# A change to a kernel

A Trainium2 kernel in raw Bass. Each change is traced through the code before it is run; then its result is given, and at the end why.

## The inputs

The reference program's inputs, by name, type and shape:

~~~text
L0_attn_x: float32 [1, 4096, 256]
L0_attn_W_kqv: float32 [256, 768]
L0_ffn_gate_weight: float32 [64, 256]
L0_ffn_e_bias: float32 [64]
L0_ffn_w1: float32 [64, 128, 256]
L0_ffn_w2: float32 [64, 256, 128]
L0_ffn_w3: float32 [64, 128, 256]
L0_ffn_shared_gate: float32 [256, 256]
L0_ffn_shared_up: float32 [256, 256]
L0_ffn_shared_down: float32 [256, 256]
L0_c: float32 [1, 256]
L0_wmod: float32 [256, 1536]
L1_attn_w_q: float32 [16, 16, 16]
L1_attn_w_k: float32 [16, 16, 16]
L1_attn_w_v: float32 [16, 16, 16]
L1_ffn_Wq: float32 [256, 512]
L1_ffn_Wk: float32 [256, 512]
L1_ffn_Wv: float32 [256, 512]
L1_ffn_Wqa: float32 [256, 64]
L1_ffn_Wqb: float32 [64, 512]
L1_ffn_Wka: float32 [256, 64]
L1_ffn_Wkb: float32 [64, 512]
L1_ffn_Wg1a: float32 [256, 16]
L1_ffn_Wg1b: float32 [16, 512]
L1_ffn_bg1: float32 [512]
L1_ffn_Wg2a: float32 [256, 16]
L1_ffn_Wg2b: float32 [16, 512]
L1_ffn_bg2: float32 [512]
L1_ffn_We: float32 [256, 4]
L1_ffn_Wga: float32 [256, 64]
L1_ffn_Wgb: float32 [64, 512]
L1_ffn_norm_w: float32 [64]
L1_ffn_Wo: float32 [512, 256]
L1_c: float32 [1, 256]
L1_wmod: float32 [256, 1536]
~~~

## The kernel

This version passes the check below. Parts that the changes do not touch are left out, as marked.

~~~python
from contextlib import ExitStack, contextmanager
import concourse.bass as bass
from concourse import mybir
P = 128
T = 4096
D = 256
KD = D // P
NT = T // P
CH = 512
NC = T // CH
TC = CH // P
LN_EPS = 1e-5
# ... lines 13 to 21 left out
E = 64
F = 128
FS = 256
CAP = 256
TOPK = 8
NGRP, GE, TOPG = 8, 8, 4
ROUTE_SCALE = 2.5
SLOTS = E * CAP
PAY = D + E
TAKEN = -1e30
SPARE = P
CLEAR_ROWS = 8
@contextmanager
def fresh_semaphores(nc, prefix):
    taken = []
    def sem(name):
        taken.append(nc.alloc_semaphore(prefix + name))
        return taken[-1]
    yield sem
    nc.clear_and_free_semaphores(taken)
    nc.all_engine_barrier()
def hold(eng, semaphore, value, passed):
    eng.wait_ge(semaphore, value)
    eng.sem_inc(passed, 1)
def modulation(nc, mod, ident, identb, c_in, w_in):
    with ExitStack() as ctx:
        sb = lambda n, s, d=F32: ctx.enter_context(nc.sbuf_tensor("mod_" + n, s, d))
        sem = ctx.enter_context(fresh_semaphores(nc, "mod_"))
# ... lines 50 to 60 left out
        c_loaded, w_loaded, c_exped, ones_set, id_clear, wide_ready, mod_summed, dve_step, ident_set = (
            sem(n) for n in ("c_loaded", "w_loaded", "c_exped", "ones_set", "id_clear", "wide_ready", "mod_summed",
# ... lines 63 to 127 left out
NG = H0 // HG
NPR = HG // 2
# ... lines 130 to 136 left out
def norm_chunk(dve, step, passed, base, x, stats, aggr, rstd, h, scale, shift, order=lambda ap: ap, out=None):
# ... lines 138 to 140 left out
    hold(dve, step, base + 1, passed)
# ... lines 142 to 156 left out
    dve.tensor_tensor(h[:, :, :] if out is None else out, order(h[:, :, :]), order(wide(shift)),
# ... lines 158 to 171 left out
def project_heads(nc, xres, mod, ident, x_in, w_in, q_laid, k_laid, v_aug, k_aux, q_aux):
    with ExitStack() as ctx:
        sb = lambda n, s, d=F32: ctx.enter_context(nc.sbuf_tensor("proj_" + n, s, d))
        pb = lambda n, s, d=F32: ctx.enter_context(nc.psum_tensor("proj_" + n, s, d))
        sem = ctx.enter_context(fresh_semaphores(nc, "proj_"))
# ... lines 177 to 185 left out
        w_loaded, aux_set = sem("w_loaded"), sem("aux_set")
        x_loaded = [sem(f"x_loaded{i}") for i in range(2)]
        norm_step, hT_summed, hT_copied, dve_passed, sp_passed = (
            sem(n) for n in ("norm_step", "hT_summed", "hT_copied", "dve_passed", "sp_passed"))
        qk_summed, qk_high, qk_parts, v_set, v_summed, v_copied = (
            sem(n) for n in ("qk_summed", "qk_high", "qk_parts", "v_set", "v_summed", "v_copied"))
        parts_stored = [sem(f"parts_stored{b}") for b in range(4)]
        v_stored = [sem(f"v_stored{i}") for i in range(2)]
        NB = 4
        cols = [D, D + P, 0, P]
        with nc.Block() as block:
            @block.sync
            def _(sp):
# ... lines 199 to 207 left out
                with sp.Fori(0, NC) as c:
                    for b in range(NB):
                        laid = q_laid if b < 2 else k_laid
                        hold(sp, qk_parts, NB * (c + 1) + b + 1, sp_passed)
# ... lines 212 to 311 left out
KB = T // CH
UNITS = KB * TC * NPR
AHEAD = 16
# ... lines 315 to 318 left out
assert UNITS == 2 * NT and AHEAD % 2 == 0 and (NG * EXPS + 1) % EB == 0 and ROWS == P // 4
def bank_of(g, n):
    return (EXPS * g + n) % EB
class Chain:
    def __init__(self, eng, semaphore, base=0, passed=None, always=False):
        self.eng, self.semaphore, self.base, self.n, self.passed, self.always = eng, semaphore, base, 0, passed, always
    def __call__(self, ins, held=False):
# ... lines 326 to 328 left out
        if self.passed is not None and (held or self.always):
            self.eng.sem_inc(self.passed, 1)
class Routing:
    def __init__(self, keep):
# ... lines 333 to 346 left out
        self.best, self.mask, self.maskb = sb("best", [P, TC, TOPK]), sb("mask", [P, TC, E]), sb("maskb", [P, TC, E], BF16)
        self.wsum, self.ranks = sb("wsum", [P, TC]), sb("ranks", [P, 2, TC, E])
        self.key8, self.none8 = sb("key8", [P, TC, TOPK]), sb("none8", [P, TC, TOPK])
        self.now = sb("now", [P, TC, TOPK], I32)
# ... lines 351 to 368 left out
    link(last, held=True)
# ... lines 370 to 416 left out
    link(last, held=True)
# ... lines 418 to 429 left out
    weights = r.pay[:, :, D:D + E]
    base, pos, fits = r.biased, r.picked, r.open
    link(eng.tensor_scalar(r.wsum[:, :], r.wsum[:, :], ROUTE_SCALE, None, ALU.mult))
    eng.tensor_tensor(weights, weights, r.wsum[:, :].unsqueeze(2).to_broadcast([P, TC, E]), ALU.mult)
    link(eng.tensor_tensor(base[:, 1, :], in_tiles[:, 0, :], r.taken[:, :], ALU.add))
    eng.tensor_tensor(pos[:, 0, :], ahead_here[:, 0, :], r.taken[:, :], ALU.add)
    for n in range(2, TC):
        link(eng.tensor_tensor(base[:, n, :], in_tiles[:, n - 1, :], base[:, n - 1, :], ALU.add))
    eng.tensor_tensor(r.taken[:, :], in_tiles[:, TC - 1, :], base[:, TC - 1, :], ALU.add)
    link(eng.tensor_tensor(pos[:, 1:TC, :], ahead_here[:, 1:TC, :], base[:, 1:TC, :], ALU.add))
    link(eng.tensor_scalar(fits[:, :, :], pos[:, :, :], float(CAP), None, ALU.is_lt))
    eng.tensor_tensor(fits[:, :, :], fits[:, :, :], r.mask[:, :, :], ALU.mult)
    link(eng.tensor_tensor(pos[:, :, :], pos[:, :, :], every_tile(r.first_row[:, :]), ALU.add))
    return eng.tensor_tensor(pos[:, :, :], pos[:, :, :], fits[:, :, :], ALU.mult)
def chosen_slots(dve, link, r):
    for n in range(TC):
        last = dve.max(out=r.key8[:, n, :], in_=r.picked[:, n, :])
    link(last)
    link(dve.tensor_scalar(r.none8[:, :, :], r.key8[:, :, :], 0.0, None, ALU.is_equal))
# ... lines 449 to 460 stand in the diff
    pool.memset(r.onesb[:, :], 1.0).then_inc(const_set, 1)
    pool.memset(r.taken[:, :], 0.0).then_inc(const_set, 1)
    pool.memset(r.power[:, :], -0.5).then_inc(const_set, 1)
    pool.memset(r.eps[:, :], LN_EPS).then_inc(const_set, 1)
    pool.wait_ge(const_set, 6)
    pool.affine_select(out=r.below[:, :, :], in_=r.below[:, :, :], compare_op=ALU.is_ge, fill=1.0, base=0,
                       pattern=[[-1, NGRP], [1, NGRP]], channel_multiplier=0).then_inc(const_set, 1)
    pool.affine_select(out=r.prior[:, :], in_=r.prior[:, :], compare_op=ALU.is_ge, fill=1.0, base=0,
                       pattern=[[-1, P]], channel_multiplier=1).then_inc(const_set, 1)
    pool.iota(r.first_row[:, :], pattern=[[CAP, E]], base=1, channel_multiplier=0,
              allow_small_or_imprecise_dtypes=True).then_inc(const_set, 1)
    pool.iota(r.spare[:, :], pattern=[[0, 1]], base=SLOTS + 1, channel_multiplier=1,
              allow_small_or_imprecise_dtypes=True).then_inc(const_set, 1)
ROUTE_CONSTANTS = 10
EXTRA = ((0, 4), (0, 6), (0, 20), (0, 22), (1, 6), (2, 6))
HEADS, TURN, LOGITS, RANKS = 0, 2, 4, 5
EXP_TILE = 9
STATS_AT, SIGMOID_AT, EXTREMES_AT, ORDER_AT, PICK_AT, MASK_AT, WSUM_AT, SLOTS_AT = (
    (0, 13), (1, 11), (1, 13), (1, 14), (1, 22), (1, 23), (2, 7), (2, 16))
assert len(EXTRA) % 2 == 0
def unit_at(k):
    return AHEAD + 2 * k + 1
def extras_ahead(g, u):
    return sum(1 for xg, xk in EXTRA if xg < g or xg == g and unit_at(xk) < u)
def unit_place(c, g, d, u):
# ... lines 486 to 489 left out
    place = UNITS * (NG * c + g + d) + u
# ... lines 491 to 493 left out
def extra_place(c, i):
    g, k = EXTRA[i]
    return UNITS * (NG * c + g + 1) + unit_at(k) + 1 + len(EXTRA) * (c - 1) + i
# ... lines 497 to 499 left out
SENT = 16 * TC * TOPK
def bias_attention(nc, q_laid, k_laid, m_rows, v_aug, x_rows, y_rows, hT_rows, xres, mod, ident, r, slots, w_router, e_bias):
    with ExitStack() as ctx:
        sb = lambda n, s, d=F32: ctx.enter_context(nc.sbuf_tensor("attn_" + n, s, d))
        pb = lambda n, s, d=F32: ctx.enter_context(nc.psum_tensor("attn_" + n, s, d))
        sem = ctx.enter_context(fresh_semaphores(nc, "attn_"))
        keys = [sb(f"keys{i}", [P, NPR, T], F32R) for i in range(2)]
        quer = [sb(f"quer{g}", [P, NPR, CH], F32R) for g in range(NG)]
        vals = sb("vals", [P, NT, HG * VW])
        probs = [sb(f"probs{i}", [P, HG, CH]) for i in range(2)]
        zeros = sb("zeros", [P, PAY])
        mpart = [sb(f"mpart{i}", [P, KB, TC * HG]) for i in range(2)]
        mmax, mrows, mturned = sb("mmax", [P, TC * HG]), sb("mrows", [P, ROWS], F32R), sb("mturned", [P, ROWS])
        ps_max = [pb(f"ps_max{i}", [P, 2, CH]) for i in range(2)]
        ps_exp = [pb(f"ps_exp{i}", [P, CH]) for i in range(EB)]
        ps_out = pb("ps_out", [P, CH])
        half = lambda h: slice(h * HALF, h * HALF + KROWS)
        k_loaded = [[sem(f"k_loaded{i}{b}") for b in range(4)] for i in range(2)]
        q_loaded = [sem(f"q_loaded{g}") for g in range(NG)]
        v_loaded = [sem(f"v_loaded{b}") for b in range(4)]
        unit_summed, unit_read, max_ready, high_ready, low_ready, rows_turned, rows_stored, rows_loaded = (
            sem(n) for n in ("unit_summed", "unit_read", "max_ready", "high_ready", "low_ready", "rows_turned",
                             "rows_stored", "rows_loaded"))
        score_ready, exp_done, pv_done, o_copied, sp_passed, pool_passed, dve_passed = (
# ... lines 524 to 532 stand in the diff
        with nc.Block() as block:
            @block.sync
            def _(sp):
                def load_keys(g, b):
                    i, n = g % 2, slice(b * QUART * P, (b + 1) * QUART * P)
                    for h in range(2):
                        src = k_laid[g * HG + h:(g + 1) * HG:2, :, n].rearrange("a r n -> r a n")
                        at = h * HALF
                        sp.dma_start(keys[i][at:at + LAID, :, n].bitcast(F32), src).then_inc(k_loaded[i][b], 16)
                        sp.dma_start(keys[i][at + LAID:at + KROWS, :, n].bitcast(F32),
                                     src[AUX:AUX + HD0]).then_inc(k_loaded[i][b], 16)
                def load_queries(c, g):
                    n = bass.ds(c * CH, CH)
                    for h in range(2):
                        src = q_laid[g * HG + h:(g + 1) * HG:2, :, n].rearrange("a r n -> r a n")
                        at = h * HALF
                        sp.dma_start(quer[g][at:at + AUX + HD0, :, :].bitcast(F32),
                                     src[0:AUX + HD0]).then_inc(q_loaded[g], 16)
                        sp.dma_start(quer[g][at + AUX + HD0:at + KROWS, :, :].bitcast(F32),
                                     src[AUX:LAID]).then_inc(q_loaded[g], 16)
                def load_vals(g, b):
                    sp.dma_start(vals[:, b * QUART:(b + 1) * QUART, :],
                                 v_aug[g, :, b * QUART:(b + 1) * QUART, :]).then_inc(v_loaded[b], 16)
                def set_rows(s, g):
                    hold(sp, rows_turned, s + 1, sp_passed)
                    sp.dma_start(m_rows.rearrange("(ct b i) -> b ct i", b=4, i=P // 4),
                                 mturned[:, :]).then_inc(rows_stored, 16)
                    hold(sp, rows_stored, 16 * (s + 1), sp_passed)
                    for h in range(2):
                        rows = m_rows.rearrange("(h r q) -> h r q", h=2, q=CH)[h]
                        at = slice(h * HALF + BIAS, h * HALF + AUX)
                        sp.dma_start(quer[g][at, :, :].bitcast(F32),
                                     rows.unsqueeze(1).to_broadcast([AUX - BIAS, NPR, CH])).then_inc(rows_loaded, 16)
                def step(c, g, last):
                    s = NG * c + g
                    for b in range(4):
                        if b == 3 and not (last and g == NG - 1):
                            set_rows(s + 1, (g + 1) % NG)
                        if not (last and g >= NG - 2):
                            hold(sp, score_ready, EXPS * s + HG * (b + 1) * QUART, sp_passed)
                            load_keys((g + 2) % NG, b)
                        if not (last and g == NG - 1):
                            hold(sp, pv_done, 2 * (NT * s + (b + 1) * QUART + 2), sp_passed)
                            load_vals((g + 1) % NG, b)
                    if not last:
                        hold(sp, score_ready, EXPS * (s + 1), sp_passed)
                        load_queries(c + 1, g)
                load_queries(0, 0)
# ... lines 581 to 592 stand in the diff
                    for g in range(NG):
                        step(c, g, False)
                for g in range(NG):
                    step(NC - 1, g, True)
            @block.gpsimd
            def _(pool):
                pool.memset(zeros[:, :], 0.0).then_inc(zeros_set, 1)
                routing_constants(pool, r, const_set)
                pool.wait_ge(zeros_set, 1)
                pool.dma_start(r.wr[:, :, :], w_router.rearrange("(k p) n -> p k n", p=P)).then_inc(w_loaded, 16)
                pool.dma_start(r.bias[:, :], e_bias.partition_broadcast(P)).then_inc(w_loaded, 16)
                step_rows = P * CLEAR_ROWS
                for b in range(SLOTS // step_rows):
                    pool.wait_ge(unit_read, 2 + UNITS + 16 * (b + 1))
                    pool.dma_start(x_rows[b * step_rows:(b + 1) * step_rows, :].rearrange("(p r) d -> p r d", p=P),
                                   zeros[:, :].unsqueeze(1).to_broadcast([P, CLEAR_ROWS, PAY])).then_inc(cleared, 16)
                pool.dma_start(y_rows[SLOTS:SLOTS + SPARE, :], zeros[:, 0:D]).then_inc(cleared, 16)
                pool.wait_ge(cleared, 16 * (SLOTS // step_rows + 1))
                pool.wait_ge(w_loaded, 32)
                def route(c):
                    link = Chain(pool, pool_step, POOL_LINKS * (c - 1), pool_passed, always=True)
                    rows = xres[:, bass.ds((c - 1) * TC, TC), :]
                    hold(pool, unit_read, read(c, HEADS + 1), pool_passed)
                    link(pool.tensor_tensor(r.heads(), r.heads(), every_tile(mod[:, GA, :]), ALU.mult))
                    pool.tensor_tensor(r.heads(), rows, r.heads(), ALU.add).then_inc(x_added, 1)
                    hold(pool, x_added, c, pool_passed)
                    pool.tensor_copy(rows, r.heads())
                    hold(pool, stats_set, c, pool_passed)
                    link(inverse_deviation(pool, link, r))
                    normalised_rows(pool, link, r, lambda j: r.heads()[:, j, :], mod).then_inc(pay_set, 1)
                    hold(pool, unit_read, read(c, TURN + 1), pool_passed)
                    pool.dma_start(hT_rows[:, :, bass.ds((c - 1) * CH, CH)], r.turned()).then_inc(h_stored, 16)
                    hold(pool, h_stored, 16 * c, pool_passed)
                    hold(pool, scored, c, pool_passed)
                    open_groups(pool, link, r).then_inc(opened, 1)
                    hold(pool, mask_set, c, pool_passed)
                    pool.tensor_tensor(r.pay[:, :, D:D + E], r.scores[:, :, :], r.mask[:, :, :],
                                       ALU.mult).then_inc(weighted, 1)
                    hold(pool, wsum_set, c, pool_passed)
# ... lines 632 to 639 stand in the diff
            @block.scalar
            def _(act):
                def exps(s, g, k):
                    act.wait_ge(pv_done, 2 * (NT * s + k + 1))
                    for j in range(HG):
                        n = HG * k + j
                        act.wait_ge(score_ready, EXPS * s + n + 1)
                        act.activation(probs[k % 2][:, j, :], ps_exp[bank_of(g, n)][:, :], ACT.Exp).then_inc(exp_done, 1)
                def copy_o(s, g):
                    act.wait_ge(pv_done, 2 * (NT * (s + 1) + 2))
                    act.activation(r.o[g][:, :], ps_out[:, :], ACT.Copy).then_inc(o_copied, 1)
                def router_exp(c):
                    act.wait_ge(unit_read, read(c, LOGITS))
                    act.activation(r.scores[:, :, :], r.scores[:, :, :], ACT.Exp, scale=-1.0).then_inc(r_exped, 1)
                def step(c, g, first):
                    s = NG * c + g
                    exps(s, g, 0)
                    if not (first and g == 0):
                        if not first and g == 1:
                            act.wait_ge(unit_summed, summed(c, HEADS + 1))
                        copy_o(s - 1, (g - 1) % NG)
                    for k in range(1, NT):
                        exps(s, g, k)
                        if not first and (g, k) == (1, EXP_TILE):
# ... lines 664 to 671 left out
            def _(dve):
# ... lines 673 to 685 left out
                def turn(s, first):
                    dve.wait_ge(low_ready, s + 1)
                    if not first:
# ... lines 689 to 695 left out
                def statistics(c, link):
                    hold(dve, x_added, c, dve_passed)
# ... lines 698 to 705 left out
                def sigmoid(c, link):
                    dve.wait_ge(r_exped, c)
# ... lines 708 to 713 left out
                def pick(c, link):
                    hold(dve, opened, c, dve_passed)
                    best_experts(dve, link, r)
                def mask(c, link):
                    expert_mask(dve, r).then_inc(mask_set, 1)
# ... lines 719 to 722 left out
                def sums(c, link):
                    dve.wait_ge(weighted, c)
                    weight_sums(dve, link, r).then_inc(wsum_set, 1)
                def set_slots(c, link):
                    hold(dve, pos_set, c, dve_passed)
                    chosen_slots(dve, link, r).then_inc(slots_set, 1)
                def pieces(c, g, u, link):
                    if (g, u) in (((xg, unit_at(xk))) for xg, xk in EXTRA):
                        i = [(xg, unit_at(xk)) for xg, xk in EXTRA].index((g, u))
                        if i < TURN:
                            heads(c, i, link)
                        elif i < LOGITS:
                            copy_h(c, i - TURN)
                        elif i == LOGITS:
                            logits(c)
                        else:
                            ranks(c, link)
                    for (at_g, at_k), piece in ((STATS_AT, statistics), (SIGMOID_AT, sigmoid), (EXTREMES_AT, extremes),
                                                (ORDER_AT, order), (PICK_AT, pick), (MASK_AT, mask), (WSUM_AT, sums),
# ... lines 742 to 751 stand in the diff
                        buffer = (u + (extras_ahead((g + d - 1) % NG, u) if link is not None else 0)) % 2
                        dve.wait_ge(unit_summed, place + 1)
                        dve.tensor_reduce(mpart[i][:, kb, TC * pair + tile::TC * NPR], ps_max[buffer][:, :, :], AX,
                                          ALU.max).then_inc(unit_read, 1)
# ... lines 756 to 766 stand in the diff
                units(0, 0, 0, behind=False)
                for g in range(NG):
# ... lines 769 to 777 stand in the diff
                maxima(STEPS - 1, 1, unit_place(NC - 1, NG - 2, 1, UNITS - 1))
                high_part(STEPS - 1)
                low_part(STEPS - 1)
                turn(STEPS - 1, False)
            @block.tensor
            def _(pe):
                pe.sem_inc(unit_read, 2)
                pe.sem_inc(pv_done, 4)
                pe.sem_inc(exp_done, 2)
                def unit_half(c, g, d, u, h):
                    at = g + d
                    kb, row = divmod(u, TC * NPR)
                    tile, pair = divmod(row, NPR)
                    if u == 0:
                        pe.wait_ge(q_loaded[at % NG], LQ * (c + at // NG + 1))
                    if row == 0 and kb % 2 == 0:
                        pe.wait_ge(k_loaded[at % 2][kb // 2], LK * (2 * (c + at // NG) + at % NG // 2 + 1))
                    place = unit_place(c, g, d, u)
                    buffer = (u + extras_ahead((at - 1) % NG, u)) % 2 if not isinstance(place, int) else place % 2
                    pe.wait_ge(unit_read, place + 1)
# ... lines 798 to 826 left out
                def extra(c, i):
# ... lines 828 to 835 left out
                    elif i < LOGITS:
# ... lines 837 to 840 left out
                    elif i == LOGITS:
# ... lines 842 to 846 left out
                    else:
                        pe.wait_ge(mask_set, c)
# ... lines 849 to 851 left out
                def step(c, g, first=False, left=2, routing=True):
                    before = (c + (g - 1) // NG, (g - 1) % NG)
                    for k in range(NT):
                        u = AHEAD + 2 * k
                        d = 1 if u < UNITS else 2
                        ahead = left >= d
                        u %= UNITS
                        for q in range(2):
# ... lines 860 to 867 left out
                            elif not first:
# ... lines 869 to 873 left out
                for u in range(UNITS):
                    unit(0, 0, 0, u)
                for u in range(AHEAD):
                    unit(0, 0, 1, u)
                for g in range(NG):
                    step(0, g, first=g == 0, routing=False)
# ... lines 880 to 900 left out
        for i in range(BIAS):
            part = rounded(rest)
            k_aux[h, i] = part
            rest = rest - part
    q_aux[:, 0:BIAS] = 1
    return k_aux, q_aux
def shared_expert(nc, xres, mod, ident, hT_rows, x_rows, r, slots, w_gate, w_up, w_down):
    with ExitStack() as ctx:
        sb = lambda n, s, d=F32: ctx.enter_context(nc.sbuf_tensor("disp_" + n, s, d))
        pb = lambda n, s, d=F32: ctx.enter_context(nc.psum_tensor("disp_" + n, s, d))
        sem = ctx.enter_context(fresh_semaphores(nc, "disp_"))
        KF = FS // P
        HB = 3
        last_c = NC - 1
        wg, wu, wd = sb("wg", [P, KD, FS]), sb("wu", [P, KD, FS]), sb("wd", [P, KF, D])
        hs = [sb(f"hs{i}", [P, KD, CH]) for i in range(HB)]
        gate, actT = sb("gate", [P, KF, CH]), sb("actT", [P, KF, CH])
        part = [sb(f"part{m}", [P, 2, D]) for m in range(2)]
        psA = [pb(f"psA{j}", [P, CH]) for j in range(TC)]
        psG, psU = ([pb(f"{n}{b}", [P, CH]) for b in range(KF)] for n in ("psG", "psU"))
# ... lines 921 to 931 stand in the diff
            @block.sync
            def _(sp):
                def load_h(c):
                    sp.dma_start(hs[c % HB][:, :, :], hT_rows[:, :, c * CH:(c + 1) * CH]).then_inc(h_loaded[c % HB], 16)
                load_h(0)
                for w, src in ((wg, w_gate), (wu, w_up), (wd, w_down)):
                    sp.dma_start(w[:, :, :], src.rearrange("(k p) n -> p k n", p=P)).then_inc(w_loaded, 16)
                for c in range(1, HB):
                    load_h(c)
                for c in range(HB, last_c):
                    sp.wait_ge(gu_summed, KF * (c - HB + 1))
                    load_h(c)
            @block.gpsimd
            def _(pool):
                link = Chain(pool, pool_step)
                pool.wait_ge(stats_set, 1)
                inverse_deviation(pool, link, r).then_inc(rstd_set, 1)
# ... lines 949 to 955 stand in the diff
                    act.wait_ge(act_done, KF * c)
                    for b in range(KF):
                        act.wait_ge(gu_summed, KF * c + b + 1)
                        act.activation(gate[:, b, :], psG[b][:, :], ACT.Silu).then_inc(gated, 1)
                gates(0)
                for k in range(KD):
                    act.wait_ge(h_turned, k + 1)
                    act.activation(r.turned()[:, k, :], psA[k][:, :], ACT.Copy).then_inc(h_copied, 1)
                act.wait_ge(r_summed, 1)
                act.activation(r.scores[:, :, :].rearrange("p n e -> p (n e)"), psR[:, 0:TC * E], ACT.Exp,
                               scale=-1.0).then_inc(r_exped, 1)
                for c in range(1, NC):
                    gates(c)
            @block.vector
            def _(dve):
                link = Chain(dve, dve_step)
                def multiply(c):
                    if c:
                        dve.wait_ge(down_summed, 2 * c)
                    for b in range(KF):
                        dve.wait_ge(gated, KF * c + b + 1)
                        dve.tensor_tensor(actT[:, b, :], psU[b][:, :], gate[:, b, :], ALU.mult).then_inc(act_done, 1)
                def add_shared(c):
                    for m in range(2):
                        rows = xres[:, c * TC + 2 * m:c * TC + 2 * m + 2, :]
                        dve.wait_ge(down_summed, 2 * c + m + 1)
# ... lines 982 to 997 left out
                dve.wait_ge(r_exped, 1)
# ... lines 999 to 1004 left out
                expert_mask(dve, r).then_inc(mask_set, 1)
                dve.wait_ge(mask_set, 1)
                link(dve.tensor_tensor(r.pay[:, :, D:D + E], r.scores[:, :, :], r.mask[:, :, :], ALU.mult))
                link(weight_sums(dve, link, r))
                dve.wait_ge(rank_summed, 1)
# ... lines 1010 to 1012 left out
                chosen_slots(dve, link, r).then_inc(slots_set, 1)
# ... lines 1014 to 1020 left out
            def _(pe):
                def gate_up(c):
# ... lines 1023 to 1025 left out
                    for b in range(KF):
                        if c:
                            pe.wait_ge(act_done, KF * (c - 1) + b + 1)
# ... lines 1029 to 1032 left out
                        mm.then_inc(gu_summed, 1)
                def down(c):
                    pe.wait_ge(act_done, KF * (c + 1))
                    for m in range(2):
# ... lines 1037 to 1043 left out
                        mm.then_inc(down_summed, 1)
# ... lines 1045 to 1055 left out
                pe.wait_ge(h_copied, KD)
# ... lines 1057 to 1060 left out
                mm.then_inc(r_summed, 1)
                gate_up(1)
                down(0)
                pe.wait_ge(mask_set, 1)
                pe.matmul(psA[3][:, 0:TC * E], r.prior[:, :], r.maskb[:, :, :], start=True, stop=True)
                pe.matmul(psA[3][:, TC * E:2 * TC * E], r.onesb[:, :], r.maskb[:, :, :], start=True,
                          stop=True).then_inc(rank_summed, 1)
# ... lines 1068 to 1071 left out
def experts(nc, ident, x_rows, y_rows, w13, w2t):
    with ExitStack() as ctx:
        sb = lambda n, s, d=F32: ctx.enter_context(nc.sbuf_tensor("exp_" + n, s, d))
        pb = lambda n, s, d=F32: ctx.enter_context(nc.psum_tensor("exp_" + n, s, d))
        sem = ctx.enter_context(fresh_semaphores(nc, "exp_"))
# ... lines 1077 to 1089 left out
        w13_loaded, w2_loaded, x_loaded, y_stored = (
            [sem(f"{n}{i}") for i in range(2)] for n in ("w13_loaded", "w2_loaded", "x_loaded", "y_stored"))
        (sp_passed, dve_passed, xT_summed, xT_copied, h_summed, gated, h_done, y_summed, y_copied, w_picked) = (
            sem(n) for n in ("sp_passed", "dve_passed", "xT_summed", "xT_copied", "h_summed", "gated", "h_done",
                             "y_summed", "y_copied", "w_picked"))
        def run(eng, turn, first, last):
            turn(0, 0, 0)
            turn(1, 0, 1)
            first(0, 0, 0)
            with eng.Fori(0, E // 2 - 1) as t:
                turn(2 * t + 2, t + 1, 0)
                first(2 * t + 1, t, 1)
                last(2 * t, t, 0)
                turn(2 * t + 3, t + 1, 1)
                first(2 * t + 2, t + 1, 0)
                last(2 * t + 1, t, 1)
            first(E - 1, E // 2 - 1, 1)
            last(E - 2, E // 2 - 1, 0)
            last(E - 1, E // 2 - 1, 1)
        with nc.Block() as block:
            @block.sync
            def _(sp):
# ... lines 1112 to 1116 left out
                def load_x(e, i):
                    sp.dma_start(x[i][:, :, :], x_rows[bass.ds(e * CAP, CAP), :].rearrange("(c p) d -> p c d", p=P)
                                 ).then_inc(x_loaded[i], 16)
                def iteration(e, i):
                    more = lambda d: not isinstance(e, int) or e + d < E
                    if more(4):
                        hold(sp, xT_summed, e + 3, sp_passed)
                        hold(sp, w_picked, e + 3, sp_passed)
                        load_x(e + 4, i)
                    if more(3):
                        hold(sp, h_summed, e + 2, sp_passed)
                        load_w13(e + 3, 1 - i)
                    if more(2):
                        hold(sp, y_summed, CT * (e + 1), sp_passed)
                        load_w2(e + 2, i)
                    hold(sp, y_copied, CT * (e + 2), sp_passed)
# ... lines 1133 to 1152 left out
            def _(act):
# ... lines 1154 to 1158 left out
                def silu(e, t, i):
# ... lines 1160 to 1162 left out
                    act.activation(gate[i][:, :], psH[i][:, :], ACT.Silu).then_inc(gated, 1)
                run(act, copy_x, silu, lambda e, t, i: None)
            @block.vector
            def _(dve):
# ... lines 1167 to 1173 left out
                def multiply(e, t, i):
                    dve.wait_ge(gated, e + 1)
# ... lines 1176 to 1199 left out
            def _(pe):
# ... lines 1201 to 1208 left out
                def first(e, t, i):
# ... lines 1210 to 1224 left out
                run(pe, turn, first, last)
# ... lines 1226 to 1231 left out
def rope_attention(nc, xres, slots, y_rows, mod_before, mod, ident, w_blocks, cos_t, sin_t):
    with ExitStack() as ctx:
        sb = lambda n, s, d=F32: ctx.enter_context(nc.sbuf_tensor("ra_" + n, s, d))
        pb = lambda n, s, d=F32: ctx.enter_context(nc.psum_tensor("ra_" + n, s, d))
        sem = ctx.enter_context(fresh_semaphores(nc, "ra_"))
# ... lines 1237 to 1240 left out
        rows, total = ([sb(f"{n}{i}", s) for i in range(2)] for n, s in (("rows", [P, TOPK, D]), ("total", [P, D])))
# ... lines 1242 to 1256 left out
        w_loaded, t_loaded = sem("w_loaded"), sem("t_loaded")
        gathered = [sem(f"gathered{i}") for i in range(2)]
        (rows_read, sum_step, norm_step, hT_summed, hT_copied, ab_summed, ab_read, rot_step, v_summed, v_copied) = (
            sem(n) for n in ("rows_read", "sum_step", "norm_step", "hT_summed", "hT_copied", "ab_summed", "ab_read",
                             "rot_step", "v_summed", "v_copied"))
        (mask_step, s_summed, s_copied, s_masked, top_ready, exped, t_turned, t_copied, o_summed, o_read, step) = (
            sem(n) for n in ("mask_step", "s_summed", "s_copied", "s_masked", "top_ready", "exped", "t_turned",
# ... lines 1264 to 1266 left out
        before = lambda s: sum(blocks(n) for n in range(s))
        plain = lambda s: before(s) - s
        following = lambda s: s // TC + 1 if s // TC + 1 < NC else None
        with nc.Block() as block:
# ... lines 1271 to 1279 left out
            def _(pool):
# ... lines 1281 to 1285 left out
                for n in range(NT):
                    if n >= 2:
                        pool.wait_ge(rows_read, n - 1)
                    for k in range(TOPK):
# ... lines 1290 to 1294 left out
            def _(pe):
# ... lines 1296 to 1319 left out
                def scores(s):
                    if s % TC == 0:
                        pe.wait_ge(rot_step, NAB * (s // TC + 1))
                    for b in range(blocks(s)):
                        g = before(s) + b
                        if g >= 2:
# ... lines 1326 to 1328 left out
                            elif g - 2 == before(s) - 1:
                                pe.wait_ge(s_masked, s)
                            elif blocks(s - 1) == 1:
# ... lines 1332 to 1355 left out
                def tile(s):
# ... lines 1357 to 1364 left out
                    for b in range(nb):
# ... lines 1366 to 1368 left out
                        if c is not None and j == 2:
                            if b == 0:
                                turn_h(c)
                            elif b <= NAB:
                                heads(c, b - 1)
                        if c is not None and j == 3 and b == 0:
                            values(c)
                    if c is not None and j == 2:
# ... lines 1377 to 1387 left out
            def _(act):
# ... lines 1389 to 1418 left out
                for s in range(NT):
# ... lines 1420 to 1422 left out
                    if c is not None and j == 1:
# ... lines 1424 to 1426 left out
                    if c is not None and j == 2:
                        copy_h(c)
                    if c is not None and j == 3:
                        copy_v(c)
            @block.vector
            def _(dve):
                link = Chain(dve, step)
                summing = Chain(dve, sum_step)
                def sum_rows(n):
                    dve.wait_ge(gathered[n % 2], 16 * TOPK * (n // 2 + 1))
# ... lines 1437 to 1512 left out
                def tile(s):
# ... lines 1514 to 1518 left out
                    if c is not None and j == 1:
                        statistics(c)
                    if c is not None and j == 2:
# ... lines 1522 to 1524 left out
                    for b in range(nb):
                        if b and b + 1 < nb:
                            copy_probs(s, b + 1)
                        if c is not None and j == 2 and 1 <= b <= NAB:
                            rotate(c, b - 1)
                    if c is not None and j == 2:
# ... lines 1531 to 1554 left out
def rope_weights(w_q, w_k, w_v):
# ... lines 1556 to 1558 left out
    for m, (w, cols) in enumerate(((w_q, None), (w_q, swap), (w_k, None), (w_k, swap), (w_v, None))):
        for h in range(H1):
            b, r = divmod(h, H1 // KD)
            to = r if cols is None else cols[h] % (H1 // KD)
# ... lines 1563 to 1576 left out
def low_rank(nc, xres, mod, ident, hT_d, low_d, m2_d, emT_d, emask, erw, tri, cen, w_low, w_e):
    with ExitStack() as ctx:
        sb = lambda n, s, d=F32: ctx.enter_context(nc.sbuf_tensor("low_" + n, s, d))
        pb = lambda n, s, d=F32: ctx.enter_context(nc.psum_tensor("low_" + n, s, d))
        sem = ctx.enter_context(fresh_semaphores(nc, "low_"))
# ... lines 1582 to 1595 left out
        w_loaded = sem("w_loaded")
        hT_stored, low_stored, m2_stored, mask_stored = (
            [sem(f"{n}{i}") for i in range(2)] for n in ("hT_stored", "low_stored", "m2_stored", "mask_stored"))
        (norm_step, dve_passed, sp_passed, hT_summed, hT_copied, low_summed, low_copied, e_summed, e_copied, tri_step,
         centered, exped, step, turned, tcopied, same_summed, same_masked) = (
            sem(n) for n in ("norm_step", "dve_passed", "sp_passed", "hT_summed", "hT_copied", "low_summed",
                             "low_copied", "e_summed", "e_copied", "tri_step", "centered", "exped", "step", "turned",
                             "tcopied", "same_summed", "same_masked"))
        with nc.Block() as block:
            @block.sync
            def _(sp):
                sp.dma_start(w[:, :, :, :], w_low).then_inc(w_loaded, 16)
                sp.dma_start(we[:, :, :], w_e.rearrange("(k p) n -> p k n", p=P)).then_inc(w_loaded, 16)
                with sp.Fori(0, NC // 2) as t:
                    for i in range(2):
                        c = 2 * t + i
                        hold(sp, hT_copied, KD * (c + 1), sp_passed)
                        sp.dma_start(hT_d[:, :, bass.ds(c * CH, CH)], hT[i][:, :, :]).then_inc(hT_stored[i], 16)
                        hold(sp, low_copied, 2 * (c + 1), sp_passed)
# ... lines 1615 to 1659 left out
            def _(dve):
                with dve.Fori(0, NC // 2) as t:
                    for i in range(2):
                        c = 2 * t + i
                        hold(dve, hT_summed, KD * c, dve_passed)
# ... lines 1665 to 1730 left out
def linear_attention(nc, xres, mod, ident, hT_d, low_d, m2_d, emT_d, emask, erw, tri, cen, w_qkv, w_up, biases, norm_w, w_o, out):
    with ExitStack() as ctx:
        sb = lambda n, s, d=F32: ctx.enter_context(nc.sbuf_tensor("gla_" + n, s, d))
        pb = lambda n, s, d=F32: ctx.enter_context(nc.psum_tensor("gla_" + n, s, d))
        sem = ctx.enter_context(fresh_semaphores(nc, "gla_"))
# ... lines 1736 to 1760 left out
        sq, on = sb("sq", [P, HL, DK]), sb("on", [P, HL, DK])
# ... lines 1762 to 1771 left out
        w_loaded = sem("w_loaded")
        loaded = [sem(f"loaded{i}") for i in range(2)]
        stored = [sem(f"stored{i}") for i in range(2)]
        (sp_passed, pool_passed, const_set, halves_step, projected, biased, gate_copied, lz_step, ls_ready, k_centered,
# ... lines 1776 to 1778 left out
         on_ready, o_turned, o_copied, y_summed, y_read, wo_set, y_ready) = (
            sem(n) for n in (
                "sp_passed pool_passed const_set halves_step projected biased gate_copied lz_step ls_ready k_centered "
# ... lines 1782 to 1784 left out
                "o_read on_ready o_turned o_copied y_summed y_read wo_set y_ready").split())
# ... lines 1786 to 1798 left out
        with nc.Block() as block:
            @block.sync
            def _(sp):
# ... lines 1802 to 1814 left out
                def store(tile):
                    m, _, i = tile
                    hold(sp, y_ready, m + 1, sp_passed)
                    sp.dma_start(out[bass.ds(m * P, P), :], ob[i][:, :]).then_inc(stored[i], 16)
                def iteration(nxt, cur, prv):
                    if nxt is not None and not (isinstance(cur[0], int) and cur[0] == NT - 2):
                        hold(sp, scores_masked, 4 * (cur[0] + 1), sp_passed)
                        hold(sp, qe_ready, cur[0] + 1, sp_passed)
                        load((cur[0] + 2, cur[1] + 1, cur[2]))
                    if prv is not None:
# ... lines 1825 to 1831 left out
            def _(pool):
# ... lines 1833 to 1844 left out
                def queries(tile):
                    m, h, i = tile
                    hold(pool, feats_copied, 4 * m + 4, pool_passed)
                    hold(pool, loaded[i], 64 * (h + 1), pool_passed)
                    hold(pool, intra_inter, m, pool_passed)
# ... lines 1850 to 1857 left out
                def keys(tile):
                    m, _, i = tile
                    hold(pool, sparse_ready, 2 * m + 1, pool_passed)
# ... lines 1861 to 1867 left out
                def root(tile):
                    m, _, i = tile
                    hold(pool, ms_ready, m + 1, pool_passed)
                    pool.tensor_tensor(ms[:, :], ms[:, :], eps[:, :], ALU.add).then_inc(eps_added, 1)
                    hold(pool, eps_added, m + 1, pool_passed)
                    pool.tensor_tensor(ms[:, :], ms[:, :], power[:, :], ALU.pow).then_inc(rms_ready, 1)
                def iteration(nxt, cur, prv):
                    if prv is not None:
                        root(prv)
                    queries(cur)
                    if nxt is not None:
                        half_masks(nxt)
                    if nxt is not None:
# ... lines 1881 to 1883 left out
            def _(act):
# ... lines 1885 to 1890 left out
                def log_sigmoids(tile, cur):
# ... lines 1892 to 1900 left out
                    if cur is not None:
# ... lines 1902 to 1934 left out
                def iteration(nxt, cur, prv):
                    copy_feats(cur)
                    if nxt is not None:
# ... lines 1938 to 1940 left out
                    if nxt is not None:
                        q2_and_v(nxt)
                    if prv is not None:
                        copy_o(prv)
                    if nxt is not None:
# ... lines 1946 to 1955 left out
            def _(dve):
# ... lines 1957 to 1976 left out
                def gated(tile):
# ... lines 1978 to 2060 left out
                def iteration(nxt, cur, prv):
                    if prv is not None:
                        mean_square(prv)
                    if nxt is not None:
# ... lines 2065 to 2067 left out
                    if prv is not None:
                        scale_o(prv)
                        gated(prv)
                    mask_scores(cur, 1)
                    if nxt is not None:
# ... lines 2073 to 2075 left out
                    if prv is not None:
                        output(prv)
                    if nxt is not None:
# ... lines 2079 to 2084 left out
                def epilogue(tile):
                    mean_square(tile)
                    scale_o(tile)
                    gated(tile)
# ... lines 2089 to 2091 left out
            def _(pe):
                pe.wait_ge(w_loaded, 112)
                pe.wait_ge(wo_set, 1)
                def project(tile, item):
# ... lines 2096 to 2110 left out
                    elif item in (Q1, K1, V):
# ... lines 2112 to 2133 left out
                def turn_o(tile, cur):
                    m, _, i = tile
                    pe.wait_ge(on_ready, m + 1)
                    if cur is not None:
# ... lines 2138 to 2155 left out
                def project_o(tile, cur):
                    m, _, i = tile
                    pe.wait_ge(o_copied, m + 1)
                    if cur is not None:
# ... lines 2160 to 2188 left out
                def intra(tile):
# ... lines 2190 to 2193 left out
                    for hh in range(HL):
                        for a in (a1, a2):
                            for late in range(2):
                                rows = slice(late * GC, late * GC + GC)
                                pe.matmul(psO[rows, hh, :], a[:, hh, rows], v[i][:, hh * DK:(hh + 1) * DK],
                                          start=(hh == 0 and a is a1), stop=False, skip_group_check=True)
# ... lines 2200 to 2210 left out
                def iteration(nxt, cur, prv):
                    ahead = lambda *items: [project(nxt, x) for x in items] if nxt is not None else None
# ... lines 2213 to 2219 left out
                    if prv is not None:
                        turn_o(prv, cur)
                    keys_values(cur)
                    if prv is not None:
# ... lines 2224 to 2235 left out
def program(nc, x, w_kqv, c0, wmod0, w_router, e_bias, w_gate, w_up, w_down, w13, w2t, c1, wmod1, w_rope, cos_t,
            sin_t, w_low, w_experts, w_qkv, w_lora_up, b_g1, b_g2, norm_w, w_o, k_aux, q_aux, out):
    dram = lambda name, shape, dt=F32: nc.dram_tensor(name, shape, dt).ap()
    with ExitStack() as whole:
# ... lines 2240 to 2248 left out
        x_rows, y_rows = dram("x_rows", (SLOTS, PAY)), dram("y_rows", (SLOTS + SPARE, D))
        project_heads(nc, xres, mod[0], ident, x, w_kqv, q_laid, k_laid, v_aug, k_aux, q_aux)
        slots = keep(whole, "slots", [P, NT, TOPK], I32)
        with ExitStack() as ctx:
            r = Routing(lambda n, s, d: keep(ctx, n, s, d))
            bias_attention(nc, q_laid, k_laid, m_rows, v_aug, x_rows, y_rows, hT_rows, xres, mod[0], ident, r, slots,
                           w_router, e_bias)
            shared_expert(nc, xres, mod[0], ident, hT_rows, x_rows, r, slots, w_gate, w_up, w_down)
        experts(nc, ident, x_rows, y_rows, w13, w2t)
# ... lines 2258 to 2308 left out
~~~

## The check

Each version is built for the chip and then run in the instruction-level simulator with its race detector on. The run must end, and the outputs must be finite and agree with the reference within bounds. A version can fail by a data race, a semaphore race, a deadlock, NaN or inf, wrong values, a read of memory that it has not written, or a refusal by the build. The simulator fills memory that was never written with NaN and refuses most reads of bytes that still belong to an earlier tile.

## Change 1, to the kernel above

~~~diff
--- before.py
+++ after.py
@@ -449,12 +449,14 @@
     link(dve.scalar_tensor_tensor(out=r.key8[:, :, :], in0=r.none8[:, :, :], scalar=r.spare[:, 0:1],
                                   in1=r.key8[:, :, :], op0=ALU.mult, op1=ALU.add))
     return dve.tensor_scalar_add(r.now[:, :, :], r.key8[:, :, :], -1.0)
-def send_rows(pool, r, x_rows, scattered):
+def send_rows(pool, r, x_rows, scattered, pace=None):
     for n in range(TC):
         for k in range(TOPK):
+            if pace is not None:
+                pace(n * TOPK + k)
             pool.indirect_dma_start(out=x_rows, out_offset=bass.IndirectOffsetOnAxis(
                 ap=r.now[:, n, k:k + 1].bitcast(U32), axis=0), in_=r.pay[:, n, :], in_offset=None,
-                bounds_check=SLOTS - 1, oob_is_err=False).then_inc(scattered, 16)
+                bounds_check=SLOTS - 1, oob_is_err=False).then_inc(scattered[(n * TOPK + k) % 2], 16)
 def routing_constants(pool, r, const_set):
     pool.memset(r.below[:, :, :], 0.0).then_inc(const_set, 1)
     pool.memset(r.prior[:, :], 0.0).then_inc(const_set, 1)
@@ -524,9 +526,10 @@
             sem(n) for n in ("score_ready", "exp_done", "pv_done", "o_copied", "sp_passed", "pool_passed", "dve_passed"))
         zeros_set, cleared, w_loaded, const_set = (sem(n) for n in ("zeros_set", "cleared", "w_loaded", "const_set"))
         (dve_step, pool_step, x_added, stats_set, pay_set, h_stored, r_exped, scored, opened, mask_set, weighted, wsum_set,
-         pos_set, slots_set, scattered) = (
+         pos_set, slots_set) = (
             sem(n) for n in ("dve_step pool_step x_added stats_set pay_set h_stored r_exped scored opened mask_set "
-                             "weighted wsum_set pos_set slots_set scattered").split())
+                             "weighted wsum_set pos_set slots_set").split())
+        scattered = [sem(f"scattered{i}") for i in range(2)]
         LK, LQ, LR = 4 * 16, 4 * 16, 2 * 16
         summed = lambda c, i: extra_place(c, i) + 1
         read = lambda c, i: extra_place(c, i) + 3
@@ -581,12 +584,12 @@
                 for b in range(4):
                     load_keys(0, b)
                 load_queries(0, 1)
-                load_keys(1, 0)
+                load_vals(0, 0)
+                for b in range(4):
+                    load_keys(1, b)
+                for b in range(1, 4):
+                    load_vals(0, b)
                 set_rows(0, 0)
-                for b in range(4):
-                    load_vals(0, b)
-                for b in range(1, 4):
-                    load_keys(1, b)
                 for g in range(2, NG):
                     load_queries(0, g)
                 with sp.Fori(0, NC - 1) as c:
@@ -632,8 +635,12 @@
                     weights_and_places(pool, link, r, r.ranks[:, 0, :, :], r.ranks[:, 1, :, :]).then_inc(pos_set, 1)
                     hold(pool, slots_set, c, pool_passed)
                     link(pool.tensor_copy(slots[:, bass.ds((c - 1) * TC, TC), :], r.now[:, :, :]))
-                    send_rows(pool, r, x_rows, scattered)
-                    hold(pool, scattered, SENT * c, pool_passed)
+                    def two_under_way(i):
+                        if i >= 2:
+                            hold(pool, scattered[i % 2], SENT // 2 * (c - 1) + 16 * (i // 2), pool_passed)
+                    send_rows(pool, r, x_rows, scattered, two_under_way)
+                    for i in range(2):
+                        hold(pool, scattered[i], SENT // 2 * c, pool_passed)
                     assert link.n == POOL_LINKS, link.n
                 with pool.Fori(1, NC) as c:
                     route(c)
@@ -742,10 +749,10 @@
                                                 (SLOTS_AT, set_slots)):
                         if (g, u) == (at_g, unit_at(at_k)):
                             piece(c, link)
-                def units(c, g, d, behind=True, first=False, link=None):
+                def units(c, g, d, behind=True, first=False, link=None, span=range(UNITS)):
                     s = NG * c + g + d
                     i = (g + d) % 2
-                    for u in range(UNITS):
+                    for u in span:
                         kb, row = divmod(u, TC * NPR)
                         tile, pair = divmod(row, NPR)
                         place = unit_place(c, g, d, u)
@@ -756,11 +763,8 @@
                         if behind:
                             if u == 0:
                                 maxima(s - 1, 1 - i, unit_place(c, g, d - 1, UNITS - 1))
-                            elif u == 1:
                                 high_part(s - 1)
-                            elif u == 2:
                                 low_part(s - 1)
-                            elif u == 3:
                                 turn(s - 1, first)
                         if link is not None:
                             pieces(c, g, u, link)
@@ -769,9 +773,13 @@
                     units(0, g, 1, first=g == 0)
                 def chunk(c, steps=NG):
                     link = Chain(dve, dve_step, DVE_LINKS * (c - 1), dve_passed)
-                    for g in range(steps):
+                    units(c, 0, 1, link=link, span=range(AHEAD, UNITS))
+                    for g in range(1, steps):
                         units(c, g, 1, link=link)
                     assert link.n == DVE_LINKS, link.n
+                    if steps == NG:
+                        units(c, NG, 1, span=range(AHEAD))
+                units(0, NG, 1, span=range(AHEAD))
                 with dve.Fori(1, NC - 1) as c:
                     chunk(c)
                 chunk(NC - 1, NG - 1)
@@ -921,11 +929,12 @@
         psR, psD = psA[2], psA[0:2]
         h_loaded = [sem(f"h_loaded{i}") for i in range(HB)]
         (w_loaded, o_turned, o_read, dve_step, pool_step, x_added, stats_set, rstd_set, pay_set, h_turned, h_copied,
-         r_summed, r_exped, mask_set, rank_summed, weighted, slots_set, scattered, gu_summed, gated, act_done, down_summed,
+         r_summed, r_exped, mask_set, rank_summed, weighted, slots_set, gu_summed, gated, act_done, down_summed,
          down_read, shared_added) = (
             sem(n) for n in ("w_loaded o_turned o_read dve_step pool_step x_added stats_set rstd_set pay_set h_turned "
-                             "h_copied r_summed r_exped mask_set rank_summed weighted slots_set scattered gu_summed "
+                             "h_copied r_summed r_exped mask_set rank_summed weighted slots_set gu_summed "
                              "gated act_done down_summed down_read shared_added").split())
+        scattered = [sem(f"scattered{i}") for i in range(2)]
         last_rows = slice(last_c * TC, NT)
         xrow = lambda j: xres[:, last_c * TC + j, :]
         with nc.Block() as block:
@@ -949,7 +958,8 @@
                 pool.wait_ge(slots_set, 1)
                 link(pool.tensor_copy(slots[:, last_rows, :], r.now[:, :, :]))
                 send_rows(pool, r, x_rows, scattered)
-                pool.wait_ge(scattered, SENT)
+                for i in range(2):
+                    pool.wait_ge(scattered[i], SENT // 2)
             @block.scalar
             def _(act):
                 def gates(c):
~~~

### Trace

1. The diff, hunk by hunk.
 - `send_rows`: a `pace` callback; `scattered` becomes a list indexed by `(n * TOPK + k) % 2`.
 - `bias_attention` semaphores: one `scattered` becomes `scattered0/1`.
 - SP prelude: `load_vals(0, 0)`, all `load_keys(1, b)`, then the other vals now come before `set_rows(0, 0)`.
 - `route`: `two_under_way` holds on `scattered[i % 2]`, and two closing holds.
 - `units`: a `span` argument; `high_part`, `low_part`, `turn` move from u = 1, 2, 3 to u = 0.
 - `chunk`: the first group covers u from AHEAD up; a tail `units(c, NG, 1, span=range(AHEAD))` is added, and one in the prelude.
 - `shared_expert`: `scattered` list, two final waits.

2. `send_rows` counts. TC = 4 and TOPK = 8 give 32 scatters a chunk, and SENT = 16·32 = 512. Each parity gets 16 scatters, i.e. 256. For c = 1: i = 2 waits for `scattered[0] >= 0 + 16`, which is scatter 0; i = 3 waits for `scattered[1] >= 16`, scatter 1; i = 16 waits for 128, the eighth even scatter (14); i = 30 waits for 240, scatter 28; i = 31 the same on the odd one. The closing holds want 256 on each. For c = 7 the base is 256·6 = 1536, exactly six finished chunks.

3. Can one wait be met by a mixture of increments? The Trainium skill on DMA engines warns that two DMAs in flight sharing one semaphore can satisfy a partial count between them. Here scatter i is issued only after scatter i−2, its predecessor on that semaphore, has reached its full count, so at most one is in flight per semaphore. Across chunks, `hold(pool, scattered[i], SENT // 2 * c, pool_passed)` empties both before i = 0 of the next chunk, which has no pace wait and needs none. No mixture is possible.

4. Is `r.pay` or `r.now` overwritten under a running scatter? Pool passes both closing holds before the next `route(c + 1)` and before its `x_added` increment. DVE's next write of `r.now` sits behind `pos_set` c + 1, which Pool raises later still. Both semaphores being held keeps every one of the 32 reads finished first.

5. `shared_expert` calls `send_rows(pool, r, x_rows, scattered)` with `pace=None`. Sixteen scatters share each semaphore, but the only wait is for the total, 256 each, and nothing else is issued on them. The full total means all landed. The tuple drops the name in both the left-hand list and the string, so 23 names still meet 23 strings; in `bias_attention` 14 meet 14. One more semaphore per phase is small beside the 256 on the core, of which some are reserved.

6. SP prelude. Do the counters depend on order? `load_keys` raises `k_loaded[i][b]` by 4·16 = 64 = LK; `load_vals` raises `v_loaded[b]` by 16; each (i, b) is still loaded once. None of the moved loads waits. `set_rows(0, 0)` waits for `rows_turned >= 1`, from DVE's `turn(0)` in `units(0, 0, 1)` at u = 0. That needs PE's unit(0,0,1,0), which needs `k_loaded[1][0]` and `q_loaded[1]`: both are issued before `set_rows`. No cycle, and all of keys 1 now being ahead of it only helps PE's later units.

7. `high_part`, `low_part`, `turn` at u = 0. Is a gap between them needed for correctness? Their bodies are mostly left out, but `turn` opens with `dve.wait_ge(low_ready, s + 1)`, and the ending of the same block already calls `maxima`, `high_part`, `low_part`, `turn` back to back with nothing between. So the chain is ordered by its own waits.

8. Can `turn` block DVE earlier than before, with PE then starved? What follows `if not first:` is left out; the natural dependency is `mturned` being stored for the step before. Unit 0 of step s is issued by PE in step s−2 at k with AHEAD + 2k = UNITS. UNITS = 2·32 = 64 is asserted; AHEAD = 16 gives k = 24. `turn(s−1)` then would need the store of s−2, made by SP's `set_rows(s−2)` in its step s−3. PE being within step s−2 implies that bias row is already loaded for the scores there. Moving three units earlier, from u = 3 to u = 0, stays at k of about 24. For the first, `first=True` skips it.

9. The DVE re-cut: is every unit reduced once, in the same order? Prelude: at = 0, then at = 1 to NG, then `units(0, NG, 1)` with u in 0..15, i.e. the head of at = NG + 1. `chunk(1)` takes u = 16..63 of `units(1, 0, 1)`, the same at, then g = 1 up, then the head of chunk 2. The loop ends with c = NC−2, whose tail is the head for NC−1. `chunk(NC - 1, NG - 1)` has `steps != NG`, so no tail, and then the final maxima. Order is identical to before; only the loop boundary shifted.

10. Tail places. For `unit_place(c, NG, 1, u)` the printed term is UNITS·(NG·c + NG + 1) + u, equal to that of (c + 1, 0, 1). The extras lines are left out; `extra_place` shows 6·(c−1) + i, and `extras_ahead(NG, u)` counts all 6, while the head of (c + 1, 0) counts 6·c + 0 because the least `unit_at` is 16 + 8 + 1 = 25 > 15. These agree. PE itself names this head as (c, NG−1, 2), the same g + d, so an argument at NG + 1 is already accepted.

11. Tail buffers. DVE with `link=None` uses `u % 2`. PE uses `u + extras_ahead((at - 1) % NG, u)`; at − 1 = NG gives group 0, with 0 extras for u < 16, so `u % 2`. In the integer case `place % 2` is also u's parity, since the extras total 6 is even. `i = (g + d) % 2` matches (c + 1, 0, 1) if NG is even, which `keys[g % 2]` loaded for `(g + 2) % NG` and `at % NG // 2` already demand.

12. Tail maxima: `unit_place(c, NG, 0, UNITS - 1)` gives 6·(c−1) + 6, against 6·c + 0 for the old (c + 1, 0, 0, 63). Equal. `s - 1` = NG·(c + 1), also as before.

13. Link count. All pieces lie at `unit_at(k)` of at least 25 (k = 4), above AHEAD; those with g = 0 fall in the trimmed span 16..63. The tail passes no link, and the assertion precedes it. `DVE_LINKS` still holds.

14. Weighing. The riskiest new access is the tail reduction of `ps_max`, whose place, buffer and `mpart` index equal the old ones; it is held by `dve.wait_ge(unit_summed, place + 1)`. The paced scatters close with `hold(pool, scattered[i], SENT // 2 * c, pool_passed)`. Residual doubt sits in the unseen bodies of `unit_place` and `turn`. The forecast is a pass.

Verdict before the run: it passes the check (chance of passing: 86 in 100).

### Result

The version passed the check. It also gave the right result on a Trainium2 chip.

## Why change 1 passed

A near version failed with a semaphore race:

~~~text
SemaphoreRace: Pool (I-1802) waits for semaphore $149 attn_scattered >= 16, which can be met by Pool (I-1795) (incremented it to 16) and also by Pool (I-1798) (incremented it to 32): on hardware the wait may pass after either.
~~~

From that version to this one:

~~~diff
--- before.py
+++ after.py
@@ -457,5 +457,5 @@
             pool.indirect_dma_start(out=x_rows, out_offset=bass.IndirectOffsetOnAxis(
                 ap=r.now[:, n, k:k + 1].bitcast(U32), axis=0), in_=r.pay[:, n, :], in_offset=None,
-                bounds_check=SLOTS - 1, oob_is_err=False).then_inc(scattered, 16)
+                bounds_check=SLOTS - 1, oob_is_err=False).then_inc(scattered[(n * TOPK + k) % 2], 16)
 def routing_constants(pool, r, const_set):
     pool.memset(r.below[:, :, :], 0.0).then_inc(const_set, 1)
@@ -527,7 +527,8 @@
         zeros_set, cleared, w_loaded, const_set = (sem(n) for n in ("zeros_set", "cleared", "w_loaded", "const_set"))
         (dve_step, pool_step, x_added, stats_set, pay_set, h_stored, r_exped, scored, opened, mask_set, weighted, wsum_set,
-         pos_set, slots_set, scattered) = (
+         pos_set, slots_set) = (
             sem(n) for n in ("dve_step pool_step x_added stats_set pay_set h_stored r_exped scored opened mask_set "
-                             "weighted wsum_set pos_set slots_set scattered").split())
+                             "weighted wsum_set pos_set slots_set").split())
+        scattered = [sem(f"scattered{i}") for i in range(2)]
         LK, LQ, LR = 4 * 16, 4 * 16, 2 * 16
         summed = lambda c, i: extra_place(c, i) + 1
@@ -637,7 +638,8 @@
                     def two_under_way(i):
                         if i >= 2:
-                            hold(pool, scattered, SENT * (c - 1) + 16 * (i - 1), pool_passed)
+                            hold(pool, scattered[i % 2], SENT // 2 * (c - 1) + 16 * (i // 2), pool_passed)
                     send_rows(pool, r, x_rows, scattered, two_under_way)
-                    hold(pool, scattered, SENT * c, pool_passed)
+                    for i in range(2):
+                        hold(pool, scattered[i], SENT // 2 * c, pool_passed)
                     assert link.n == POOL_LINKS, link.n
                 with pool.Fori(1, NC) as c:
@@ -928,9 +930,10 @@
         h_loaded = [sem(f"h_loaded{i}") for i in range(HB)]
         (w_loaded, o_turned, o_read, dve_step, pool_step, x_added, stats_set, rstd_set, pay_set, h_turned, h_copied,
-         r_summed, r_exped, mask_set, rank_summed, weighted, slots_set, scattered, gu_summed, gated, act_done, down_summed,
+         r_summed, r_exped, mask_set, rank_summed, weighted, slots_set, gu_summed, gated, act_done, down_summed,
          down_read, shared_added) = (
             sem(n) for n in ("w_loaded o_turned o_read dve_step pool_step x_added stats_set rstd_set pay_set h_turned "
-                             "h_copied r_summed r_exped mask_set rank_summed weighted slots_set scattered gu_summed "
+                             "h_copied r_summed r_exped mask_set rank_summed weighted slots_set gu_summed "
                              "gated act_done down_summed down_read shared_added").split())
+        scattered = [sem(f"scattered{i}") for i in range(2)]
         last_rows = slice(last_c * TC, NT)
         xrow = lambda j: xres[:, last_c * TC + j, :]
@@ -956,5 +959,6 @@
                 link(pool.tensor_copy(slots[:, last_rows, :], r.now[:, :, :]))
                 send_rows(pool, r, x_rows, scattered)
-                pool.wait_ge(scattered, SENT)
+                for i in range(2):
+                    pool.wait_ge(scattered[i], SENT // 2)
             @block.scalar
             def _(act):
~~~

The change could most easily have broken at the paced scatters, where a wait for part of a count is put on DMAs still under way. `hold(pool, scattered[i % 2], SENT // 2 * (c - 1) + 16 * (i // 2), pool_passed)` stays right because `.then_inc(scattered[(n * TOPK + k) % 2], 16)` gives neighbouring scatters different semaphores. When Pool holds before scatter i, those possibly unfinished are i−2 and i−1. They lie on opposite parities, so only i−2 can bring the awaited semaphore to its value.

The near version had one semaphore and waited for `SENT * (c - 1) + 16 * (i - 1)`. For c = 1 and i = 2 that is 16, with scatters 0 and 1 both in flight on it. The message says so: `attn_scattered >= 16`, met by I-1795 (to 16) and also by I-1798 (to 32). Likely those are scatters 0 and 1, and I-1802 the hold before scatter 2.

The rule comes from the message, and the Trainium skill's page on DMA engines agrees: one semaphore per in-flight slot, since a later DMA's increments can fill an earlier one's count. In `shared_expert`, unpaced, only the total of 256 per semaphore is awaited.

The trace in hindsight. Steps 2 and 3 decided it: at most one scatter is in flight per semaphore, and the closing holds empty both before the next chunk. Recounted: 32 scatters, 16 per parity, 256 per semaphore; 1536 at c = 7; i = 31 waits for 240.

Step 5's counts hold: after the removal `shared_expert` has 23 names for 23 strings, and `bias_attention` has 14 for 14.

Steps 7, 8 and 10 rest partly on left-out lines: the bodies of `high_part` and `low_part`, what follows `if not first:` in `turn`, and part of `unit_place`. Step 8's "natural dependency" is a guess. The pass settles these for the simulator, and the correct chip run shows the same program finishing there.

To carry over. When a wait for part of a count is added between DMAs on one queue, list the DMAs that may be unfinished at that wait; if two of them raise the awaited semaphore and neither's increment is ordered after the other's, the count does not name which one landed.
